# A change to a kernel

A Trainium2 kernel in Tile. Each change is traced through the code before it is run; then its result is given, and at the end why.

## The inputs

From the reference program:

~~~python
kernel_name = 'mk_recurrent_d1_jaxref_r2_63b9a3'
_drawn_inputs = setup_inputs
def setup_inputs(seed: int=0):
    np.random.seed(seed)
    _w = jnp.asarray
    def _L0_attn_setup():
        import jax, jax.numpy as jnp
        import numpy as np
        import math
        B, L, D, N = (8, 2048, 512, 16)
        key = jax.random.key(seed)
        k1, k2, k3, k4, k5, k6 = jax.random.split(key, 6)
        return {'x': jax.random.normal(k1, (B, L, D), dtype=jnp.float32), 'delta': jax.random.normal(k2, (D, N, 1), dtype=jnp.float32), 'alpha': jax.random.normal(k3, (D, N, 1), dtype=jnp.float32), 'beta': jax.random.normal(k4, (D, N, 1), dtype=jnp.float32), 'gamma': jax.random.normal(k5, (D, N), dtype=jnp.float32), 'omega': jax.random.normal(k6, (D,), dtype=jnp.float32)}
    _L0_attn_in = _L0_attn_setup()
    def _L0_ffn_setup():
        import jax, jax.numpy as jnp
        import numpy as np
        D_MODEL = 512
        NUM_EXPERTS = 8
        TOP_K = 2
        key = jax.random.key(seed)
        ks = jax.random.split(key, 5)
        scale = 1.0 / np.sqrt(D_MODEL)
        x = jax.random.normal(ks[0], (4, 1024, D_MODEL), dtype=jnp.float32)
        We = jax.random.uniform(ks[1], (NUM_EXPERTS, D_MODEL, D_MODEL), jnp.float32, -scale, scale)
        be = jax.random.uniform(ks[2], (NUM_EXPERTS, D_MODEL), jnp.float32, -scale, scale)
        Wg = jax.random.uniform(ks[3], (NUM_EXPERTS, D_MODEL), jnp.float32, -scale, scale)
        bg = jax.random.uniform(ks[4], (NUM_EXPERTS,), jnp.float32, -scale, scale)
        return {'x': x, 'We': We, 'be': be, 'Wg': Wg, 'bg': bg}
    _L0_ffn_in = _L0_ffn_setup()
    _d = {'L0_attn_x': _L0_attn_in['x'], 'L0_attn_delta': _L0_attn_in['delta'], 'L0_attn_alpha': _L0_attn_in['alpha'], 'L0_attn_beta': _L0_attn_in['beta'], 'L0_attn_gamma': _L0_attn_in['gamma'], 'L0_attn_omega': _L0_attn_in['omega'], 'L0_ffn_We': _L0_ffn_in['We'], 'L0_ffn_be': _L0_ffn_in['be'], 'L0_ffn_Wg': _L0_ffn_in['Wg'], 'L0_ffn_bg': _L0_ffn_in['bg']}
    _x0 = _d['L0_attn_x']
    _d['L0_attn_x'] = jax.random.normal(jax.random.fold_in(jax.random.key(seed), 1), (2, 4096, 512), dtype=_x0.dtype)
    del _x0
    return _d
def setup_inputs(seed=0):
    import zlib
    import numpy as np
    out = dict(_drawn_inputs(seed))
    spreads = {}
    factors = {'L0_ffn_be': 4.592}
    for name, (base, spread) in spreads.items():
        noise = np.random.default_rng([zlib.crc32(name.encode()), seed]).standard_normal(out[name].shape)
        drawn = base * np.exp(spread * noise) if base else spread * noise
        out[name] = jnp.asarray(drawn.astype(out[name].dtype))
    for name, factor in factors.items():
        out[name] = (out[name] * factor).astype(out[name].dtype)
    return out
~~~

## The kernel

This version passes the check below. Lines that stand in the diff are not repeated here, as marked.

~~~python
from contextlib import ExitStack
import concourse.bass as bass
import concourse.tile as tile
from concourse import mybir
from concourse.masks import make_identity
from concourse._compat import with_exitstack
FP = mybir.dt.float32
BF = mybir.dt.bfloat16
U32 = mybir.dt.uint32
I32 = mybir.dt.int32
AF = mybir.ActivationFunctionType
ALU = mybir.AluOpType
AX = mybir.AxisListType
# ... lines 14 to 21 stand in the diff
    tc: tile.TileContext,
    x: bass.AP,
    x_rev: bass.AP,
    params: bass.AP,
    omega: bass.AP,
    w_e: bass.AP,
    b_e: bass.AP,
    w_g: bass.AP,
    b_g: bass.AP,
    out: bass.AP,
    n_batch: int,
):
    nc = tc.nc
    C, _, D = x_rev.shape
    T = C * P
    NE = w_e.shape[0]
    KD = D // P
    N = params.shape[2] * P // D
    GD = P // N
    G = D // GD
    CB = C // n_batch
    NT = C + NE - 1
    QD = D // 4
    GQ = QD // GD
# ... lines 46 to 56 stand in the diff
    o_idx = [const.tile([P, NT], U32, name=f"o_idx{r}") for r in range(2)]
# ... lines 58 to 64 stand in the diff
        return ap.to_broadcast(list(shape))
    with ExitStack() as ab:
        abc = ab.enter_context(tc.tile_pool(name="ab_const", bufs=1))
        xn = big[:, 0:4, :].rearrange("p i (c d) -> p c i d", d=QD)
        xs = [big[:, i, :].rearrange("p (c d) -> p d c", d=QD) for i in range(4)]
        steps = abc.tile([P, P + 1], FP)
        carry = abc.tile([P, NP * n_batch, CB], FP)
        lnq = abc.tile([P, G], FP)
        q_chunk = abc.tile([P, G], FP)
        coef_p = abc.tile([P, G, NP], FP)
        stats = abc.tile([P, C, 4], FP)
# ... lines 76 to 82 stand in the diff
            steps, pattern=[[1, P + 1]], base=0, channel_multiplier=0,
            allow_small_or_imprecise_dtypes=True,
        )
        with ExitStack() as ph0:
            su = ph0.enter_context(tc.tile_pool(name="setup", bufs=1))
            xtp = ph0.enter_context(tc.tile_pool(name="xnT", bufs=2))
            ps_t = ph0.enter_context(tc.tile_pool(name="ps_t", bufs=3, space=PSUM))
            ps_k = ph0.enter_context(tc.tile_pool(name="ps_k", bufs=1, space=PSUM))
            ps_g = ph0.enter_context(tc.tile_pool(name="ps_g", bufs=2, space=PSUM))
            def late(i, n, m):
                return big[:, i, (C - n) * QD : (C - n) * QD + m]
            LC = 4
# ... lines 95 to 101 stand in the diff
            wg_sb = su.tile([P, KD, 32], FP)
            nc.gpsimd.memset(wg_sb, 0.0)
            nc.sync.dma_start(out=par, in_=params)
            nc.sync.dma_start(out=om, in_=omega)
            nc.sync.dma_start(out=wg_sb[:, :, 0:NE], in_=w_g)
            nc.sync.dma_start(out=gate_b, in_=b_g.to_broadcast([P, NE]))
            pa = su.tile([P, 2, G], FP)
            q = su.tile([P, G], FP)
            coef = su.tile([P, G], FP)
            nc.scalar.activation(pa, par[:, 0:2, :], AF.Sigmoid)
            nc.vector.tensor_mul(q, pa[:, 0, :], pa[:, 1, :])
            nc.vector.tensor_scalar(q, q, -1.0, 1.0, ALU.mult, ALU.add)
            nc.scalar.activation(lnq, q, AF.Ln)
            nc.vector.tensor_mul(coef, pa[:, 0, :], par[:, 2, :])
            nc.vector.scalar_tensor_tensor(
                coef, par[:, 3, :], float(N) ** -0.5, coef, ALU.mult, ALU.mult
            )
            own = su.tile([P, GD], FP)
            nc.gpsimd.memset(own, 1.0)
            nc.gpsimd.affine_select(
                out=own, in_=own, compare_op=ALU.is_ge, fill=0.0,
                base=0, pattern=[[-N, GD]], channel_multiplier=1,
            )
            nc.gpsimd.affine_select(
                out=own, in_=own, compare_op=ALU.is_ge, fill=0.0,
                base=N - 1, pattern=[[N, GD]], channel_multiplier=-1,
            )
            nc.gpsimd.memset(coef_w, 0.0)
            for a in range(NR):
                nc.gpsimd.tensor_tensor(
                    coef_w.rearrange("p (b a) j -> p a b j", a=NR)[:, a, :, a * GD : (a + 1) * GD],
                    bc(own.unsqueeze(1), P, G // NR, GD),
                    bc(coef.rearrange("p (b a) -> p a b", a=NR)[:, a, :].unsqueeze(2), P, G // NR, GD),
                    ALU.mult,
                )
            nc.gpsimd.memset(kp, 0.0)
            k_ps = ps_k.tile([P, KD, P], FP)
            for dt in range(KD):
                for h in range(2):
                    ex = ex_b[h].rearrange("p (j a t) -> p j a t", j=NR, a=2)
                    rates = lnq.rearrange("p (k j a) -> p k j a", k=KD, j=NR)[
                        :, dt, :, 2 * h : 2 * h + 2
                    ]
                    nc.gpsimd.tensor_tensor(
                        ex, bc(steps[:, 0:P].unsqueeze(1).unsqueeze(1), P, NR, 2, P),
                        bc(rates.unsqueeze(3), P, NR, 2, P), ALU.mult,
                    )
                    flat = ex.rearrange("p j a t -> p (j a t)")
                    nc.scalar.activation(flat, flat, AF.Exp)
                    for a in range(2):
                        for j in range(NR):
                            g = dt * 16 + j * 4 + 2 * h + a
                            nc.tensor.matmul(
                                k_ps[32 * j : 32 * j + 32, dt, :], coef_w[:, g, :], ex[:, j, a, :],
                                start=h == 0 and a == 0, stop=h == 1 and a == 1,
                            )
            nc.vector.tensor_copy(kp[:, :, P - 1 : 2 * P - 1], k_ps)
            nc.vector.tensor_add(kp[:, :, P - 1], kp[:, :, P - 1], om)
            nc.sync.dma_start(out=k_dram.rearrange("(dt p) m -> p dt m", p=P), in_=kp)
            nc.scalar.activation(q_chunk, lnq, AF.Exp, scale=float(P))
            own_p = su.tile([P, NP], FP)
            nc.gpsimd.tensor_add(own_p, own[:, 0:NP], own[:, NP : 2 * NP])
            for i in range(2, NR):
                nc.gpsimd.tensor_add(own_p, own_p, own[:, i * NP : (i + 1) * NP])
            nc.gpsimd.tensor_tensor(
                coef_p, bc(own_p.unsqueeze(1), P, G, NP), bc(coef.unsqueeze(2), P, G, NP), ALU.mult
            )
            nc.gpsimd.memset(carry, 1.0)
            nc.gpsimd.memset(carry[:, :, 0:1], 0.0)
            nc.gpsimd.memset(flip, 0.0)
            nc.gpsimd.affine_select(
                out=flip, in_=flip, compare_op=ALU.not_equal, fill=1.0,
                base=1 - P, pattern=[[1, P]], channel_multiplier=1,
# ... lines 175 to 182 stand in the diff
                    nc.vector.bn_stats(st[:, i, :], xt[:, i, :])
                    nc.vector.bn_aggr(stats[:, c + i, 2:4], st[:, i, :])
                rstd = stats[:, c : c + LC, 3]
                nc.scalar.activation(rstd, rstd, AF.Sqrt, bias=eps)
                nc.vector.reciprocal(rstd, rstd)
                xnT = xnT_b[c // LC % 2].rearrange("p (k c t) -> p k c t", k=KD, c=LC)
                for i in range(LC):
                    engine = nc.gpsimd if i == LC - 1 else nc.vector
                    engine.tensor_scalar(
                        xn[:, c + i, :, :], xt[:, i, :].rearrange("p (i d) -> p i d", d=QD),
                        stats[:, c + i, 2:3], stats[:, c + i, 3:4], ALU.subtract, ALU.mult,
                    )
                    pt = ps_t.tile([P, KD, P], FP, tag="pt")
                    for k in range(KD):
                        nc.tensor.transpose(pt[:, k, :], xn[:, c + i, k, :], ident)
                    nc.scalar.copy(xnT[:, :, i, :], pt)
                lq = ps_g.tile([P, P], FP, tag="lq")
                for k in range(KD):
                    for i in range(LC):
                        nc.tensor.matmul(
                            lq[32 * i : 32 * i + 32, :], wg_sb[:, k, :], xnT[:, k, i, :],
                            start=k == 0, stop=k == KD - 1,
                        )
                lqs = xtp.tile([P, P], FP, tag="lqs")
                nc.scalar.copy(lqs, lq)
                lt = ps_t.tile([P, LC, 32], FP, tag="pt")
                nc.tensor.transpose(lt.rearrange("p c j -> p (c j)"), lqs, ident)
                nc.vector.tensor_add(
# ... lines 211 to 226 stand in the diff
        )
        nc.gpsimd.iota(
# ... lines 229 to 237 stand in the diff
        nc.gpsimd.memset(mask[:, :, 0:1], 0.0)
        nc.gpsimd.memset(ones, 1.0)
        nc.gpsimd.memset(tri, 1.0)
        nc.gpsimd.affine_select(
            out=tri, in_=tri, compare_op=ALU.is_gt, fill=0.0,
            base=0, pattern=[[1, P]], channel_multiplier=-1,
        )
        ohs = [rtile("oh0", None, BF), rtile("oh1", None, BF)]
        tmp = rtile("tmp")
# ... lines 247 to 353 stand in the diff
        def load_toep(g):
# ... lines 355 to 394 stand in the diff
                    P, NS * NP, n_batch, CB - 1,
# ... lines 396 to 411 stand in the diff
            return pys
        def outputs(u, i, pys, toep):
            g = u * NS + i
            for r in range(NR):
                for d in range(NP):
# ... lines 417 to 423 stand in the diff
                        )
# ... lines 425 to 495 stand in the diff
            spare[region] = at + n * width
# ... lines 497 to 519 stand in the diff
            for before in puts:
                tc.declare_no_dep(
                    put.ins, before.ins, reason="each token has one slot: other rows"
                )
            puts.append(put)
        held_e = {}
        def experts_of(r, j, engine):
            n = 4
            key = (r, j // n, engine)
            if key not in held_e:
                j0 = j // n * n
                j1 = min(j0 + n, NT)
                _, held_e[key] = nc.values_load_multi_w_load_instructions(
                    e_idx[r][0:1, j0:j1], engines=[engine], min_val=0, max_val=NE - 1,
                    skip_runtime_bounds_check_because="a count of NE - 1 comparisons",
                )
            return held_e[key][j % n]
        work_list = [(r, j) for r in range(2) for j in range(NT)]
        def x_of(i):
            r, j = work_list[i]
            if r == 1 and j < FIRST:
                return x_b[j]
            return yx_b[i % len(yx_b)][:, D : 2 * D]
        def fetch(i):
            r, j = work_list[i]
            if r == 0 or j < FIRST:
                gather(x_of(i), x, x_idx[r][:, j : j + 1])
            if r == 1:
                gather(sg_b[j % len(sg_b)], s_dram[:, :], x_idx[r][:, j : j + 1])
# ... lines 549 to 632 stand in the diff
):
    import numpy as np
    import concourse.bacc as bacc
    from concourse.bass_utils import run_bass_kernel_spmd
    x = np.asarray(L0_attn_x)
    B, L, D = x.shape
    N = np.asarray(L0_attn_gamma).shape[-1]
    NE = np.asarray(L0_ffn_We).shape[0]
    C, KD = B * L // P, D // P
    def by_state(a):
        return np.asarray(a).reshape(D * N // P, P).T
    arrays = {
        "x": x.reshape(C * P, D),
        "x_rev": x.reshape(C, P, D)[:, ::-1, :],
        "params": np.stack(
            [by_state(a) for a in (L0_attn_delta, L0_attn_alpha, L0_attn_beta, L0_attn_gamma)],
            axis=1,
        ),
        "omega": np.asarray(L0_attn_omega).reshape(KD, P).T,
        "w_e": np.asarray(L0_ffn_We).transpose(0, 2, 1),
        "b_e": np.asarray(L0_ffn_be).reshape(1, NE, D),
        "w_g": np.asarray(L0_ffn_Wg).T.reshape(KD, P, NE).transpose(1, 0, 2),
        "b_g": np.asarray(L0_ffn_bg).reshape(1, NE),
    }
    arrays = {f"in_{k}": np.ascontiguousarray(a) for k, a in arrays.items()}
    nc = bacc.Bacc("TRN2", target_bir_lowering=False, num_devices=1)
    args = [
        nc.dram_tensor(k, a.shape, mybir.dt.from_np(a.dtype), kind="ExternalInput").ap()
        for k, a in arrays.items()
    ]
    args.append(nc.dram_tensor("out_0", (C * P, D), FP, kind="ExternalOutput").ap())
    with tile.TileContext(nc) as tc:
        tile_ssm_then_moe(tc, *args, n_batch=B)
    r = run_bass_kernel_spmd(nc, [arrays], core_ids=[0])
    return r.results[0]["out_0"].reshape(B, L, D)
~~~

## The check

Each version is built for the chip and then run in the instruction-level simulator with its race detector on. The run must end, and the outputs must be finite and agree with the reference within bounds. A version can fail by a data race, a semaphore race, a deadlock, NaN or inf, wrong values, a read of memory that it has not written, or a refusal by the build. The simulator fills memory that was never written with NaN and refuses most reads of bytes that still belong to an earlier tile. Tile gives a tile its slot at its first write; tiles of one tag take their slots in the order in which the code first writes them, while other ready work may be reordered; a deadlock over slots is found when the kernel is built. The race detector takes semaphore waits and drains, with what follows from them, as order. Queue order serves between TensorE's matmuls and transposes, except in the row-tile case below; on another engine it does not order a compute instruction's write after an earlier compute instruction's read, whatever the distance. It also counts as data races, when nothing orders them, two engines on one PSUM bank and 32-partition quadrant, reads included; two matmuls from different row tiles of one tiling mode into one bank and quadrant; and two Pool instructions in which different Q7 cores both read or both write the same 16 partitions, the cores being counted from each operand's start partition. A wait on an engine's compute instruction covers its earlier compute instructions. Most reads of SBUF or PSUM bytes last written under another tensor's name are refused, padding included.

## Change 1, to the kernel above

~~~diff
--- before.py
+++ after.py
@@ -14,8 +14,30 @@
 P = 128
 EPS = 1e-5
 SX = 4
-AHEAD = 5
+AHEAD = 6
 NOWHERE = float(1 << 20)
+class InOrder:
+    def __init__(self, tc):
+        self.tc = tc
+        self.last = {}
+        self.info = mybir.DependencyInfo(
+            mybir.DependencyClass.NoSync, mybir.DependencyReason.SCHED_ONLY
+        )
+        for name in ("tensor", "vector", "scalar", "gpsimd", "sync"):
+            setattr(self, name, InOrderEngine(self, getattr(tc.nc, name)))
+    def follow(self, made):
+        before = self.last.get(made.ins.engine)
+        if before is not None:
+            self.tc.add_manual_dep(made.ins, before.name, self.info, reason="in order")
+        self.last[made.ins.engine] = made.ins
+        return made
+class InOrderEngine:
+    def __init__(self, order, engine):
+        self.order = order
+        self.engine = engine
+    def __getattr__(self, name):
+        make = getattr(self.engine, name)
+        return lambda *args, **kwargs: self.order.follow(make(*args, **kwargs))
 @with_exitstack
 def tile_ssm_then_moe(
     ctx: ExitStack,
@@ -46,11 +68,13 @@
     NR = 4
     NP = GD // NR
     NS = 4
+    TB = 4
     PSUM = bass.MemoryType.PSUM
     const = ctx.enter_context(tc.tile_pool(name="const", bufs=1))
     dram = ctx.enter_context(tc.tile_pool(name="dram", bufs=1, space=bass.MemoryType.DRAM))
     k_dram = dram.tile([D, 2 * P], FP)
     s_dram = dram.tile([T, D + SX], FP)
+    slot_dram = [dram.tile([NT * P, 1], FP, name=f"slot{r}") for r in range(2)]
     yx_dram = dram.tile([T, 2 * D], FP)
     ident = const.tile([P, P], FP)
     x_idx = [const.tile([P, NT], U32, name=f"x_idx{r}") for r in range(2)]
@@ -58,7 +82,8 @@
     e_idx = [const.tile([P, NT], I32, name=f"e_idx{r}") for r in range(2)]
     make_identity(nc, ident)
     eps = const.tile([P, 1], FP)
-    sm = const.tile([P, 4, 12], FP)
+    io = InOrder(tc)
+    sm = const.tile([P, 6, 12], FP)
     nc.gpsimd.memset(eps, EPS)
     big = const.tile([P, 5, QD * C], FP)
     def bc(ap, *shape):
@@ -76,7 +101,7 @@
         gate_b = abc.tile([P, NE], FP)
         flip = abc.tile([P, P], FP)
         logits = abc.tile([P, C, NE], FP)
-        ldk = ab.enter_context(tc.tile_pool(name="toep", bufs=3))
+        ldk = ab.enter_context(tc.tile_pool(name="toep", bufs=TB))
         state = ab.enter_context(tc.tile_pool(name="state", bufs=1))
         work = ab.enter_context(tc.tile_pool(name="ab_work", bufs=2))
         nc.gpsimd.iota(
@@ -95,7 +120,7 @@
             xt_b = [big[:, 4, i * LC * D : (i + 1) * LC * D] for i in range(3)]
             ex_b = [big[:, 4, (3 * LC + 2 * i) * D : (3 * LC + 2 * i + 2) * D] for i in range(2)]
             coef_w = late(0, 16, G * 32).rearrange("p (g j) -> p g j", j=32)
-            xnT_b = [su.tile([P, KD * LC * P], FP, name="xnT"), late(2, 16, KD * LC * P)]
+            xnT_b = [late(2, 16, KD * LC * P), late(3, 16, KD * LC * P)]
             kp = late(1, 8, KD * 2 * P).rearrange("p (k m) -> p k m", k=KD)
             par = su.tile([P, 4, G], FP)
             om = su.tile([P, KD], FP)
@@ -175,8 +200,8 @@
             )
             for c in range(0, C, LC):
                 if c == C - 24:
-                    xnT_b[1] = big[:, 4, 3 * LC * D : 4 * LC * D]
-                xt = xt_b[c // LC % 3].rearrange("p (c d) -> p c d", d=D)
+                    xt_b, xnT_b = xt_b[0:2], [xt_b[2], big[:, 4, 3 * LC * D : 4 * LC * D]]
+                xt = xt_b[c // LC % len(xt_b)].rearrange("p (c d) -> p c d", d=D)
                 nc.sync.dma_start(out=xt, in_=x_rev[c : c + LC].rearrange("c p d -> p c d"))
                 st = xtp.tile([P, LC, 6], FP, tag="st")
                 for i in range(LC):
@@ -211,16 +236,14 @@
                     logits[:, c : c + LC, :], lt[:, :, 0:NE], bc(gate_b.unsqueeze(1), P, LC, NE)
                 )
         rt = ab.enter_context(tc.tile_pool(name="route", bufs=1))
-        rt2 = ab.enter_context(tc.tile_pool(name="route2", bufs=2))
         def rtile(name, shape=None, dt=FP):
             return rt.tile(shape or [P, C, NE], dt, name=name)
         iota_e = rtile("iota_e", [P, NE])
-        iota_s = rtile("iota_s", [P, P], BF)
         iota_f = rtile("iota_f", [P, P])
         mask = rtile("mask", [P, NE, C], BF)
         tri = rtile("tri", [P, P], BF)
         ones = rtile("ones", [P, P], BF)
-        back = rtile("back", [P, 1])
+        token = rtile("token", [P, C])
         nc.gpsimd.iota(
             iota_e, pattern=[[1, NE]], base=-NE, channel_multiplier=0,
             allow_small_or_imprecise_dtypes=True,
@@ -229,9 +252,8 @@
             iota_f, pattern=[[1, P]], base=0, channel_multiplier=0,
             allow_small_or_imprecise_dtypes=True,
         )
-        nc.gpsimd.tensor_copy(iota_s, iota_f)
         nc.gpsimd.iota(
-            back, pattern=[[1, 1]], base=P - 1, channel_multiplier=-1,
+            token, pattern=[[P, C]], base=P - 1, channel_multiplier=-1,
             allow_small_or_imprecise_dtypes=True,
         )
         nc.gpsimd.memset(mask, 1.0)
@@ -247,107 +269,97 @@
         tmp2 = logits
         tops = [rtile("top0", [P, C]), rtile("top1", [P, C])]
         first = rtile("first", [P, C])
-        lo = [rtile(f"lo{r}", [P, C]) for r in range(2)]
-        hi = [rtile(f"hi{r}", [P, C]) for r in range(2)]
-        i32 = rtile("i32", [P, 2, C], I32)
+        slots = [rtile(f"slots{r}", [P, C], U32) for r in range(2)]
         te = rtile("te", [P, 5, NE])
         te_i = rtile("te_i", [P, NE], I32)
-        ef = rtile("ef", [P, 2, NT])
-        ts = rtile("ts", [P, 2, NT])
+        ef = rtile("ef", [P, NT])
+        by_slot = rtile("by_slot", [P, P])
+        nc.gpsimd.memset(ef, NOWHERE)
+        for r in range(2):
+            nc.sync.dma_start(out=slot_dram[r].rearrange("(p j) o -> p (j o)", j=NT), in_=ef)
         def top2():
             for r in range(2):
                 top, oh = tops[r], ohs[r]
-                nc.vector.tensor_reduce(top, logits, AX.X, ALU.max)
-                nc.vector.tensor_tensor(
+                io.vector.tensor_reduce(top, logits, AX.X, ALU.max)
+                io.vector.tensor_tensor(
                     oh, logits, bc(top.unsqueeze(2), P, C, NE), ALU.is_equal
                 )
-                nc.vector.scalar_tensor_tensor(
+                io.vector.scalar_tensor_tensor(
                     tmp, oh, -float(NE), bc(iota_e.unsqueeze(1), P, C, NE), ALU.mult, ALU.add
                 )
-                nc.vector.tensor_reduce(first, tmp, AX.X, ALU.min)
-                nc.vector.tensor_scalar(first, first, float(NE), None, ALU.add)
-                nc.vector.tensor_tensor(
+                io.vector.tensor_reduce(first, tmp, AX.X, ALU.min)
+                io.vector.tensor_scalar(first, first, float(NE), None, ALU.add)
+                io.vector.tensor_tensor(
                     oh, bc(iota_e.unsqueeze(1), P, C, NE), bc(first.unsqueeze(2), P, C, NE),
                     ALU.is_equal,
                 )
                 if r == 0:
-                    nc.vector.scalar_tensor_tensor(
+                    io.vector.scalar_tensor_tensor(
                         logits, oh, -3.0e38, logits, ALU.mult, ALU.add
                     )
-            nc.vector.tensor_sub(first, tops[0], tops[1])
-            nc.scalar.activation(stats[:, :, 0], first, AF.Sigmoid)
-            nc.scalar.activation(stats[:, :, 1], first, AF.Sigmoid, scale=-1.0)
-        def positions(r, ps_r):
-            oh = ohs[r]
-            flat = oh.rearrange("p c e -> p (c e)")
-            pre = ps_r.tile([P, C, NE], FP, tag="rt", name=f"pre{r}")
-            tot = ps_r.tile([P, C, NE], FP, tag="tot", name=f"tot{r}")
-            nc.tensor.matmul(tot.rearrange("p c e -> p (c e)"), ones, flat, start=True, stop=True)
-            nc.tensor.matmul(pre.rearrange("p c e -> p (c e)"), tri, flat, start=True, stop=True)
-            by_e = tmp.rearrange("p c e -> p (c e)").rearrange("p (e c) -> p e c", e=NE)
-            upto = tmp2.rearrange("p c e -> p (c e)").rearrange("p (e c) -> p e c", e=NE)
-            nc.vector.tensor_copy(by_e, tot.rearrange("p c e -> p e c"))
-            nc.vector.tensor_tensor_scan(
+            io.vector.tensor_sub(first, tops[0], tops[1])
+            io.scalar.activation(stats[:, :, 0], first, AF.Sigmoid)
+            io.scalar.activation(stats[:, :, 1], first, AF.Sigmoid, scale=-1.0)
+        by_e = tmp.rearrange("p c e -> p (c e)").rearrange("p (e c) -> p e c", e=NE)
+        upto = tmp2.rearrange("p c e -> p (c e)").rearrange("p (e c) -> p e c", e=NE)
+        def count(r):
+            tot = ps_r.tile([P, C, NE], FP, tag="rt", name=f"tot{r}")
+            io.tensor.matmul(
+                tot.rearrange("p c e -> p (c e)"), ones, ohs[r].rearrange("p c e -> p (c e)"),
+                start=True, stop=True,
+            )
+            io.vector.tensor_copy(by_e, tot.rearrange("p c e -> p e c"))
+            io.vector.tensor_tensor_scan(
                 upto.rearrange("p e c -> p (e c)"), mask.rearrange("p e c -> p (e c)"),
                 by_e.rearrange("p e c -> p (e c)"), 0.0, ALU.mult, ALU.add,
             )
             n_t, ends, starts, one = (te[:, i, :] for i in range(4))
-            nc.vector.tensor_scalar(te_i, upto[:, :, C - 1], float(P - 1), None, ALU.add)
-            nc.vector.tensor_scalar(te_i, te_i, 7, None, ALU.arith_shift_right)
-            nc.vector.tensor_copy(n_t, te_i)
-            nc.vector.memset(one, 1.0)
-            nc.vector.tensor_tensor_scan(ends, one, n_t, 0.0, ALU.mult, ALU.add)
-            nc.vector.tensor_sub(starts, ends, n_t)
-            nc.vector.tensor_scalar(starts, starts, float(P), None, ALU.mult)
-            nc.vector.memset(ef[:, 0, :], 0.0)
+            io.vector.tensor_scalar(te_i, upto[:, :, C - 1], float(P - 1), None, ALU.add)
+            io.vector.tensor_scalar(te_i, te_i, 7, None, ALU.arith_shift_right)
+            io.vector.tensor_copy(n_t, te_i)
+            io.vector.memset(one, 1.0)
+            io.vector.tensor_tensor_scan(ends, one, n_t, 0.0, ALU.mult, ALU.add)
+            io.vector.tensor_sub(starts, ends, n_t)
+            io.vector.tensor_scalar(starts, starts, float(P), None, ALU.mult)
+            io.vector.memset(ef, 0.0)
             for e in range(NE - 1):
-                nc.vector.scalar_tensor_tensor(
-                    ef[:, 0, :], iota_f[:, 0:NT], ends[:, e : e + 1], ef[:, 0, :],
-                    ALU.is_ge, ALU.add,
-                )
-            nc.vector.tensor_copy(e_idx[r], ef[:, 0, :])
-            nc.vector.tensor_sub(upto, upto, by_e)
-            nc.vector.tensor_add(upto, upto, bc(starts.unsqueeze(2), P, NE, C))
-            nc.vector.tensor_add(tmp, pre, upto.rearrange("p e c -> p c e"))
-            nc.vector.tensor_mul(tmp, tmp, oh)
-            nc.vector.tensor_reduce(first, tmp, AX.X, ALU.add)
-            nc.vector.tensor_copy(i32[:, 0, :], first)
-            nc.vector.tensor_scalar(i32[:, 1, :], i32[:, 0, :], 127, None, ALU.bitwise_and)
-            nc.vector.tensor_copy(lo[r], i32[:, 1, :])
-            nc.vector.tensor_scalar(i32[:, 1, :], i32[:, 0, :], 7, None, ALU.arith_shift_right)
-            nc.vector.tensor_copy(hi[r], i32[:, 1, :])
-        def table_step(r, c, tab):
-            at = rt2.tile([P, P], BF, tag="at")
-            nc.vector.tensor_scalar(at, iota_s, lo[r][:, c : c + 1], None, ALU.is_equal)
-            val = rt2.tile([P, 2, NT], BF, tag="val")
-            vals = [float(c + 1), back]
-            for f in range(2):
-                nc.vector.tensor_scalar(
-                    val[:, f, :], iota_s[:, 0:NT], hi[r][:, c : c + 1], vals[f],
-                    ALU.is_equal, ALU.mult,
-                )
-            nc.tensor.matmul(
-                tab.rearrange("p f j -> p (f j)"), at,
-                val.rearrange("p f j -> p (f j)"), start=c == 0, stop=c == C - 1,
-            )
-        def table_end(r, tab):
-            nc.vector.tensor_copy(ts, tab)
-            row, none = ef[:, 0, :], ef[:, 1, :]
-            nc.vector.scalar_tensor_tensor(
-                row, ts[:, 0, :], float(P), ts[:, 1, :], ALU.mult, ALU.add
-            )
-            nc.vector.tensor_scalar(
-                x_idx[r], row, float(-P), 0.0, ALU.add, ALU.max
-            )
-            nc.vector.tensor_scalar(
-                none, ts[:, 0, :], 0.0, NOWHERE + P, ALU.is_equal, ALU.mult
-            )
-            nc.vector.scalar_tensor_tensor(
-                o_idx[r], row, float(-P), none, ALU.add, ALU.add
-            )
+                io.vector.scalar_tensor_tensor(
+                    ef, iota_f[:, 0:NT], ends[:, e : e + 1], ef, ALU.is_ge, ALU.add
+                )
+            io.vector.tensor_copy(e_idx[r], ef)
+            io.vector.tensor_sub(upto, upto, by_e)
+            io.vector.tensor_add(upto, upto, bc(starts.unsqueeze(2), P, NE, C))
+        def place(r):
+            pre = ps_r.tile([P, C, NE], FP, tag="rt", name=f"pre{r}")
+            io.tensor.matmul(
+                pre.rearrange("p c e -> p (c e)"), tri, ohs[r].rearrange("p c e -> p (c e)"),
+                start=True, stop=True,
+            )
+            io.vector.tensor_add(tmp, pre, upto.rearrange("p e c -> p c e"))
+            io.vector.tensor_mul(tmp, tmp, ohs[r])
+            io.vector.tensor_reduce(first, tmp, AX.X, ALU.add)
+            io.vector.tensor_copy(slots[r], first)
+        kept = {0: [], 1: []}
+        def tell(r, c):
+            put = io.gpsimd.indirect_dma_start(
+                out=slot_dram[r][:, :],
+                out_offset=bass.IndirectOffsetOnAxis(ap=slots[r][:, c : c + 1], axis=0),
+                in_=token[:, c : c + 1], in_offset=None, bounds_check=NT * P - 1, oob_is_err=False,
+            )
+            for before in kept[r]:
+                tc.declare_no_dep(put.ins, before.ins, reason="each token has its own slot")
+            kept[r].append(put)
+        def read_slots(r):
+            io.sync.dma_start(
+                out=by_slot[0:NT, :], in_=slot_dram[r].rearrange("(j p) o -> j (p o)", p=P)
+            )
+        def index(r):
+            ts = ps_r.tile([P, NT], FP, tag="rt", name=f"ts{r}")
+            io.tensor.transpose(ts, by_slot[0:NT, :], ident[0:NT, 0:NT])
+            io.vector.tensor_copy(o_idx[r], ts)
+            io.vector.tensor_scalar(x_idx[r], ts, float(T - 1), None, ALU.min)
         ps_w = ab.enter_context(tc.tile_pool(name="ps_w", bufs=1, space=PSUM))
-        ps_h = ab.enter_context(tc.tile_pool(name="ps_h", bufs=1, space=PSUM))
-        ps_y = ab.enter_context(tc.tile_pool(name="ps_y", bufs=NR, space=PSUM))
+        ps_y = ab.enter_context(tc.tile_pool(name="ps_y", bufs=NR + 2, space=PSUM))
         ps_r = ab.enter_context(tc.tile_pool(name="ps_r", bufs=1, space=PSUM))
         adds = state.tile([P, NS * NP, n_batch, CB], FP)
         nc.gpsimd.memset(adds[:, :, :, 0:1], 0.0)
@@ -355,40 +367,45 @@
             chans = slice(g * GD, (g + 1) * GD)
             toep = ldk.tile([P, GD, P], FP, tag="toep")
             src = k_dram[chans, 0:P]
-            nc.sync.dma_start(
+            io.sync.dma_start(
                 out=toep,
                 in_=bass.AP(src.tensor, src.offset, [[1, P], [2 * P, GD], [1, P]]),
             )
             return toep
-        def states(u):
+        def powers_of(u):
             gs = slice(u * NS, (u + 1) * NS)
             powers = work.tile([P, NS, P + 1], FP, tag="powers")
-            nc.gpsimd.tensor_tensor(
+            io.gpsimd.tensor_tensor(
                 powers, bc(steps.unsqueeze(1), P, NS, P + 1),
                 bc(lnq[:, gs].unsqueeze(2), P, NS, P + 1), ALU.mult,
             )
-            nc.scalar.activation(powers, powers, AF.Exp)
+            io.scalar.activation(powers, powers, AF.Exp)
             decay = work.tile([P, NS, NP * C], FP, tag="decay", bufs=1)
-            nc.gpsimd.tensor_tensor(
+            io.gpsimd.tensor_tensor(
                 decay, bc(carry.rearrange("p s c -> p (s c)").unsqueeze(1), P, NS, NP * C),
                 bc(q_chunk[:, gs].unsqueeze(2), P, NS, NP * C), ALU.mult,
             )
-            pw = ps_w.tile([P, NS, P], FP)
+            return powers, decay
+        def turn_powers(u, powers):
+            pw = ps_w.tile([P, NS, P], FP, tag="hw")
             for i in range(NS):
-                nc.tensor.transpose(pw[:, i, :], powers[:, i, 0:P], ident)
+                io.tensor.transpose(pw[:, i, :], powers[:, i, 0:P], ident)
             w = work.tile([P, NS, P], FP, tag="w", bufs=1)
-            nc.vector.tensor_copy(w, pw)
-            ph = ps_h.tile([P, NS, NP, C], FP)
+            io.vector.tensor_copy(w, pw)
+            return w
+        def states(u, w, decay):
+            gs = slice(u * NS, (u + 1) * NS)
+            ph = ps_w.tile([P, NS, NP, C], FP, tag="hw")
             for i in range(NS):
                 g = u * NS + i
                 for r in range(NR):
                     at = g % GQ * GD + r * NP
-                    nc.tensor.matmul(
+                    io.tensor.matmul(
                         ph[32 * r : 32 * r + 32, i, :, :], w[:, i, 32 * r : 32 * r + 32],
                         xs[g // GQ][:, at : at + NP, :], start=True, stop=True,
                     )
             by_seq = ph.rearrange("p i d (b c) -> p (i d) b c", b=n_batch)
-            nc.vector.tensor_mul(
+            io.vector.tensor_mul(
                 adds[:, :, :, 1:CB], by_seq[:, :, :, 0 : CB - 1],
                 bc(
                     coef_p[:, gs, :].rearrange("p g d -> p (g d)").unsqueeze(2).unsqueeze(3),
@@ -396,16 +413,16 @@
                 ),
             )
             s = work.tile([P, NS, NP, C], FP, tag="s")
-            nc.vector.tensor_tensor_scan(
+            io.vector.tensor_tensor_scan(
                 s.rearrange("p i d c -> p (i d c)"), decay.rearrange("p i c -> p (i c)"),
                 adds.rearrange("p d b c -> p (d b c)"), 0.0, ALU.mult, ALU.add,
             )
-            return powers, s
+            return s
         def outputs_begin(u, powers, s):
             pys = [ps_y.tile([P, NS, NP, C], FP, tag="py", name=f"py{r}") for r in range(NR)]
             for i in range(NS):
                 for r in range(NR):
-                    nc.tensor.matmul(
+                    io.tensor.matmul(
                         pys[r][:, i, :, :], powers[32 * r : 32 * r + 32, i, 1 : P + 1],
                         s[32 * r : 32 * r + 32, i, :, :], start=i == 0, stop=False,
                     )
@@ -417,7 +434,7 @@
                     ch = r * NP + d
                     for h in range(2):
                         half = slice(h * P // 2, (h + 1) * P // 2)
-                        nc.tensor.matmul(
+                        io.tensor.matmul(
                             pys[r][half, i, d, :], toep[:, ch, half],
                             xs[g // GQ][:, g % GQ * GD + ch, :],
                             start=False, stop=i == NS - 1 and d == NP - 1,
@@ -425,71 +442,89 @@
         def outputs_end(u, sq, pys):
             to = sq.rearrange("p c (s i r d) -> p s r i d c", i=NS, r=NR, d=NP)
             for r in range(NR):
-                nc.scalar.copy(to[:, u * NS % GQ // NS, r], pys[r])
+                copy = io.scalar.copy if r < NR - 1 else io.vector.tensor_copy
+                copy(to[:, u * NS % GQ // NS, r], pys[r])
         def keep_stats():
             ps = ps_r.tile([P, C, 4], FP, tag="rt", name="ps_stats")
-            nc.tensor.matmul(
+            io.tensor.matmul(
                 ps.rearrange("p c v -> p (c v)"), flip, stats.rearrange("p c v -> p (c v)"),
                 start=True, stop=True,
             )
             sf = tmp.rearrange("p c e -> p (c e)")[:, 0 : 4 * C].rearrange("p (c v) -> p c v", v=4)
-            nc.vector.tensor_copy(sf, ps)
-            nc.sync.dma_start(
+            io.vector.tensor_copy(sf, ps)
+            io.sync.dma_start(
                 out=s_dram[:, D : D + 4].rearrange("(c p) v -> p c v", p=P), in_=sf
             )
-        todo = []
-        tabs = {}
-        def open_table(r):
-            tabs[r] = ps_r.tile([P, 2, NT], FP, tag="tot", name=f"tab{r}")
-        todo.append([top2])
-        todo.append([lambda: positions(0, ps_r)])
-        todo.append([keep_stats])
-        todo.append([lambda: open_table(0)])
-        for c in range(0, C, 4):
-            todo.append([lambda c=c, i=i: table_step(0, c + i, tabs[0]) for i in range(4)])
-        todo.append([lambda: table_end(0, tabs[0])])
-        todo.append([lambda: positions(1, ps_r)])
-        todo.append([lambda: open_table(1)])
-        for c in range(0, C, 4):
-            todo.append([lambda c=c, i=i: table_step(1, c + i, tabs[1]) for i in range(4)])
-        todo.append([lambda: table_end(1, tabs[1])])
         w_all = big[:, 1:3, :].rearrange("p i (e k d) -> p (i e) k d", k=KD, d=D)
-        def load_experts(half):
-            for e in range(half * NE // 2, (half + 1) * NE // 2):
-                nc.sync.dma_start(out=w_all[:, e], in_=w_e[e].rearrange("(k p) h -> p k h", p=P))
-        held = states(0)
-        sq = None
+        def load_expert(e, half):
+            ks = slice(half * KD // 2, (half + 1) * KD // 2)
+            io.sync.dma_start(
+                out=w_all[:, e, ks], in_=w_e[e].rearrange("(k p) h -> p k h", p=P)[:, ks]
+            )
+        NC = 8
+        def store(qi, part):
+            cs = slice(part * C // NC, (part + 1) * C // NC)
+            io.sync.dma_start(
+                out=s_dram[:, D * qi // 4 : D * (qi + 1) // 4].rearrange(
+                    "(c p) d -> p c d", p=P
+                )[:, cs],
+                in_=sq_of(qi)[:, cs],
+            )
+        def sq_of(qi):
+            return big[:, (4, 0, 4, 0)[qi], :].rearrange("p (c d) -> p c d", d=QD)
+        between = {}
+        def at(n, f, *args):
+            between.setdefault(n, []).append((f, args))
+        at(0, top2)
+        for r in range(2):
+            at(3 + 4 * r, count, r)
+            at(5 + 4 * r, place, r)
+            for c in range(C):
+                at(6 + 22 * r + c // 3, tell, r, c)
+            at(31 + 22 * r, read_slots, r)
+            at(35 + 22 * r, index, r)
+        at(12, keep_stats)
+        for e in range(NE):
+            for half in range(2):
+                at(GQ * 2 + 1 + 4 * e + 2 * half, load_expert, e, half)
+        for qi in range(3):
+            for part in range(NC):
+                at(GQ * (qi + 1) + 2 + part, store, qi, part)
+        toeps = {g: load_toep(g) for g in range(TB - 1)}
+        powers, decay, s_in = {}, {}, {}
+        for u in range(2):
+            powers[u], decay[u] = powers_of(u)
+            s_in[u] = states(u, turn_powers(u, powers[u]), decay[u])
         for u in range(G // NS):
-            if u * NS % GQ == 0:
-                qi = u * NS // GQ
-                sq = big[:, (4, 0, 4, 0)[qi], :].rearrange("p (c d) -> p c d", d=QD)
-                if qi >= 2:
-                    load_experts(qi - 2)
-            ahead = states(u + 1) if (u + 1) * NS < G else None
-            pys = outputs_begin(u, *held)
+            pys = outputs_begin(u, powers.pop(u), s_in.pop(u))
+            ahead = u + 2 if (u + 2) * NS < G else None
             for i in range(NS):
-                toep = load_toep(u * NS + i)
-                if todo:
-                    for f in todo.pop(0):
-                        f()
-                outputs(u, i, pys, toep)
-            outputs_end(u, sq, pys)
-            held = ahead
-            if (u + 1) * NS % GQ == 0:
-                nc.sync.dma_start(
-                    out=s_dram[:, qi * QD : (qi + 1) * QD].rearrange("(c p) d -> p c d", p=P),
-                    in_=sq,
-                )
-        while todo:
-            for f in todo.pop(0):
-                f()
+                g = u * NS + i
+                if g + TB - 1 < G:
+                    toeps[g + TB - 1] = load_toep(g + TB - 1)
+                if ahead and i == 0:
+                    powers[ahead], decay[ahead] = powers_of(ahead)
+                if ahead and i == 2:
+                    w = turn_powers(ahead, powers[ahead])
+                outputs(u, i, pys, toeps.pop(g))
+                for f, args in between.pop(g, []):
+                    f(*args)
+            if ahead:
+                s_in[ahead] = states(ahead, w, decay[ahead])
+            outputs_end(u, sq_of(u * NS // GQ), pys)
+        assert not between, between
+        io.sync.dma_start(
+            out=big[:, 4, 0 : NE * D].rearrange("p (e d) -> p e d", d=D),
+            in_=b_e.to_broadcast([P, NE, D]),
+        )
+        for part in range(NC):
+            store(3, part)
     with ExitStack() as cc:
         mp = cc.enter_context(tc.tile_pool(name="more", bufs=1))
         ps_t = cc.enter_context(tc.tile_pool(name="ps_t2", bufs=2, space=PSUM))
         ps_e = cc.enter_context(tc.tile_pool(name="ps_e", bufs=4, space=PSUM))
         w_sb = big[:, 1:3, :].rearrange("p i (e k d) -> p (i e) k d", k=KD, d=D)
         be_sb = big[:, 4, 0 : NE * D].rearrange("p (e d) -> p e d", d=D)
-        nc.sync.dma_start(out=be_sb, in_=b_e.to_broadcast([P, NE, D]))
         spare = {4: NE * D, 3: 0, 0: 0}
         def buffers(n, region, width):
             at = spare[region]
@@ -497,23 +532,24 @@
             assert spare[region] <= QD * C
             return [big[:, region, at + i * width : at + (i + 1) * width] for i in range(n)]
         FIRST = AHEAD + 1
-        xn_b = buffers(2, 4, D) + buffers(1, 3, D)
-        xnT_b = buffers(2, 4, D) + buffers(1, 3, D)
-        yx_b = buffers(2, 4, 2 * D) + buffers(4, 3, 2 * D)
-        yx_b += [mp.tile([P, 2 * D], FP, name=f"yx{i}") for i in range(3)]
-        sg_b = buffers(5, 3, D + SX) + [mp.tile([P, D + SX], FP, name=f"sg{i}") for i in range(3)]
+        def more(n, width, name):
+            return [mp.tile([P, width], FP, name=f"{name}{i}") for i in range(n)]
+        xn_b = buffers(2, 4, D) + more(1, D, "xn")
+        xnT_b = buffers(2, 4, D) + more(2, D, "xnT")
+        yx_b = buffers(2, 4, 2 * D) + buffers(5, 3, 2 * D) + more(4, 2 * D, "yx")
+        sg_b = buffers(4, 3, D + SX) + more(6, D + SX, "sg")
         y_b = buffers(4, 0, D)
-        g_b = buffers(4, 0, D)
+        g_b = buffers(3, 0, D)
         o_b = buffers(4, 0, D)
-        x_b = buffers(4, 0, D) + [mp.tile([P, D], FP, name=f"x{i}") for i in range(FIRST - 4)]
+        x_b = buffers(5, 0, D) + more(FIRST - 5, D, "x")
         def gather(to, of, idx):
-            nc.gpsimd.indirect_dma_start(
+            io.gpsimd.indirect_dma_start(
                 out=to, out_offset=None, in_=of,
                 in_offset=bass.IndirectOffsetOnAxis(ap=idx, axis=0),
             )
         puts = []
         def scatter(to, r, j, of):
-            put = nc.gpsimd.indirect_dma_start(
+            put = io.gpsimd.indirect_dma_start(
                 out=to, out_offset=bass.IndirectOffsetOnAxis(ap=o_idx[r][:, j : j + 1], axis=0),
                 in_=of, in_offset=None, bounds_check=T - 1, oob_is_err=False,
             )
@@ -549,84 +585,114 @@
         def fetch_first(i):
             r, j = work_list[i]
             gather(yx_b[i % len(yx_b)], yx_dram[:, :], x_idx[r][:, j : j + 1])
+        def mean_of(i):
+            m = sm[:, i % 6, :]
+            io.vector.bn_stats(m[:, 0:6], x_of(i))
+            io.vector.bn_aggr(m[:, 6:8], m[:, 0:6])
+            io.scalar.activation(m[:, 8:9], m[:, 7:8], AF.Sqrt, bias=eps)
         def normalise(i):
             r, j = work_list[i]
             if r == 0:
-                m = sm[:, i % 4, :]
-                nc.vector.bn_stats(m[:, 0:6], x_of(i))
-                nc.vector.bn_aggr(m[:, 6:8], m[:, 0:6])
-                nc.scalar.activation(m[:, 8:9], m[:, 7:8], AF.Sqrt, bias=eps)
-                nc.vector.reciprocal(m[:, 8:9], m[:, 8:9])
+                m = sm[:, i % 6, :]
+                io.vector.reciprocal(m[:, 8:9], m[:, 8:9])
                 mean, rstd = m[:, 6:7], m[:, 8:9]
             else:
                 sg = sg_b[j % len(sg_b)]
                 mean, rstd = sg[:, D + 2 : D + 3], sg[:, D + 3 : D + 4]
-            nc.vector.tensor_scalar(
+            io.vector.tensor_scalar(
                 xn_b[i % len(xn_b)], x_of(i), mean, rstd, ALU.subtract, ALU.mult
             )
         def turn(i):
             xn = xn_b[i % len(xn_b)]
             pt = ps_t.tile([P, KD, P], FP)
             for k in range(KD):
-                nc.tensor.transpose(pt[:, k, :], xn[:, k * P : (k + 1) * P], ident)
-            nc.scalar.copy(xnT_b[i % len(xnT_b)], pt.rearrange("p k t -> p (k t)"))
+                io.tensor.transpose(pt[:, k, :], xn[:, k * P : (k + 1) * P], ident)
+            io.scalar.copy(xnT_b[i % len(xnT_b)], pt.rearrange("p k t -> p (k t)"))
         def expert(i):
             r, j = work_list[i]
             e = experts_of(r, j, mybir.EngineType.PE)
             xnT = xnT_b[i % len(xnT_b)]
             pe = ps_e.tile([P, D], FP, tag="pe")
             for k in range(KD):
-                nc.tensor.matmul(
+                io.tensor.matmul(
                     pe, xnT[:, k * P : (k + 1) * P],
                     w_sb[:, bass.ds(e, 1), k, :].rearrange("p e d -> p (e d)"),
                     start=k == 0, stop=k == KD - 1,
                 )
             return pe
-        def combine(i, pe):
+        def bias_of(i):
             r, j = work_list[i]
             e = experts_of(r, j, mybir.EngineType.DVE)
-            be = be_sb[:, bass.ds(e, 1), :].rearrange("p e d -> p (e d)")
+            return be_sb[:, bass.ds(e, 1), :].rearrange("p e d -> p (e d)")
+        def weights_of(i):
+            sg = sg_b[work_list[i][1] % len(sg_b)]
+            return sg[:, D : D + 1], sg[:, D + 1 : D + 2]
+        def end_first(i, pe):
+            r, j = work_list[i]
             yx = yx_b[i % len(yx_b)]
-            if r == 0:
-                nc.vector.tensor_add(yx[:, 0:D], pe, be)
-                scatter(yx_dram[:, :], r, j, yx)
-                return
-            sg = sg_b[j % len(sg_b)]
-            w1, w2 = sg[:, D : D + 1], sg[:, D + 1 : D + 2]
+            io.vector.tensor_add(yx[:, 0:D], pe, bias_of(i))
+            scatter(yx_dram[:, :], r, j, yx)
+        def take_first(i):
+            w1, w2 = weights_of(i)
+            io.scalar.activation(
+                y_b[i % len(y_b)], yx_b[i % len(yx_b)][:, 0:D], AF.Copy, scale=w1
+            )
+        def add_bias(i):
+            w1, w2 = weights_of(i)
             y = y_b[i % len(y_b)]
-            nc.scalar.activation(y, yx[:, 0:D], AF.Copy, scale=w1)
-            nc.vector.scalar_tensor_tensor(y, be, w2, y, ALU.mult, ALU.add)
-            nc.vector.scalar_tensor_tensor(y, pe, w2, y, ALU.mult, ALU.add)
-            nc.scalar.activation(g_b[i % len(g_b)], y, AF.Silu)
+            io.vector.scalar_tensor_tensor(y, bias_of(i), w2, y, ALU.mult, ALU.add)
+        def add_expert(i, pe):
+            w1, w2 = weights_of(i)
+            y = y_b[i % len(y_b)]
+            io.vector.scalar_tensor_tensor(y, pe, w2, y, ALU.mult, ALU.add)
+            io.scalar.activation(g_b[i % len(g_b)], y, AF.Silu)
         def put_out(i):
             r, j = work_list[i]
             g, o = g_b[i % len(g_b)], o_b[i % len(o_b)]
-            nc.vector.tensor_mul(g, g, sg_b[j % len(sg_b)][:, 0:D])
-            nc.vector.tensor_add(o, g, yx_b[i % len(yx_b)][:, D : 2 * D])
+            io.vector.tensor_mul(g, g, sg_b[j % len(sg_b)][:, 0:D])
+            io.vector.tensor_add(o, g, yx_b[i % len(yx_b)][:, D : 2 * D])
             scatter(out, r, j, o)
         n = len(work_list)
         for i in range(AHEAD):
             fetch(i)
-        for i in range(2):
+        for i in range(3):
+            mean_of(i)
             normalise(i)
-        turn(0)
-        for i, (r, j) in enumerate(work_list):
-            if i == NT:
-                for ii in range(NT, NT + AHEAD):
-                    fetch_first(ii)
+            if i < 2:
+                turn(i)
+        held = None
+        for i in range(n + 1):
+            r = work_list[i][0] if i < n else 1
+            ended = work_list[i - 1][0] if i else None
             if i + AHEAD < n:
                 fetch(i + AHEAD)
-                if i >= NT:
-                    fetch_first(i + AHEAD)
+            if i + 3 < NT:
+                mean_of(i + 3)
+            if ended == 0:
+                end_first(i - 1, held)
+            if i == NT:
+                for ii in range(NT, NT + AHEAD + 1):
+                    fetch_first(ii)
+            elif i > NT and i + AHEAD < n:
+                fetch_first(i + AHEAD)
+            if ended == 1:
+                add_expert(i - 1, held)
+            if i + 3 < n:
+                normalise(i + 3)
             if i + 2 < n:
-                normalise(i + 2)
-            if i + 1 < n:
-                turn(i + 1)
-            pe = expert(i)
-            combine(i, pe)
-            if i > NT:
+                turn(i + 2)
+            if i < n:
+                pe = expert(i)
+            if i >= NT:
+                if i == NT:
+                    take_first(i)
+                if i < n:
+                    add_bias(i)
+                if i + 1 < n:
+                    take_first(i + 1)
+            if ended == 1:
                 put_out(i - 1)
-        put_out(n - 1)
+            held = pe
 def kernel(
     L0_attn_x, L0_attn_delta, L0_attn_alpha, L0_attn_beta, L0_attn_gamma, L0_attn_omega,
     L0_ffn_We, L0_ffn_be, L0_ffn_Wg, L0_ffn_bg,
~~~

### Trace

1. Hunks in order.
- `AHEAD` 6, so `FIRST` = 7. `InOrder` chains each engine's instructions with NoSync edges.
- `TB` = 4, `slot_dram`, `sm` [P,6,12], toep pool at 4 slots.
- `xnT_b` moves wholly inside `big`, and `xt_b` is cut to two buffers at `c == C - 24`.
- `rt2`, `iota_s`, `back`, `lo`, `hi`, `i32`, `ts` go. `token`, `slots`, `by_slot` come.
- Routing becomes `count`, `place`, `tell`, `read_slots`, `index`.
- `ps_h` goes, `ps_y` gets 6 slots, tag "hw" is shared by `pw` and `ph`.
- `states` splits in three, with a look-ahead of two trips.
- `outputs_end` sends r=3 to VectorE.
- A `between` schedule is added, and the `b_e` load moves.
- The expert buffers and expert loop are rebuilt.

2. Sizes: C=64, T=8192, NE=8, KD=4, N=16, GD=8, G=64, CB=32, NT=71, QD=128, GQ=16, NR=4, NP=2, NS=4. There are 16 trips of u, and u+2 exists up to u=13.

3. PSUM: "hw" 1 bank (`pw` 4×128, `ph` 4×2×64 = 512 fp32), "py" 6, "rt" 1 (64×8 = 512; `ts` 71). The total is 8 banks, which fits.

4. The direction of the edge. The line is `add_manual_dep(made.ins, before.name, self.info, ...)`. The first argument is the instruction receiving the edge and the second names the one it follows, which fits the new instruction waiting on the earlier one. The body of the call is not printed. The trace takes each engine's `io.` instructions as held in code order.

5. Tags with look-ahead. The prologue is `for u in range(2): powers[u], decay[u] = powers_of(u); s_in[u] = states(...)`.
- "decay" has `bufs=1`. decay(0) is last read by the scan in states(0), before decay(1) is written. In the loop, decay(u+2) is written at i=0 of trip u, and decay(u+1) was read by states(u+1) at the end of trip u−1. One slot is enough.
- "w" has `bufs=1`. w(u+2) is written at i=2 and read by states(u+2) in the same trip.
- "powers" has 2 slots. powers(u) is last read in `outputs_begin(u)`, which comes before `powers_of(u+2)`. powers(u+1) holds the other slot.
- "s" has 2 slots. s(u) is released by `outputs_begin(u)`, and s(u+2) is written later in trip u.
- "hw" runs pw, copy to w, ph, `tensor_mul`, next pw. Each release precedes the next write in code order.

6. "py" has 6 slots. `outputs_begin(u+1)` writes py0 and py1 into free slots, and py2 waits for the copies of `outputs_end(u)`. Those copies wait on TensorE's `outputs(u,3)`, which is earlier in TensorE order, so no cycle forms. Each `pys[r]` is read by one engine only.

7. toep: the prologue loads g=0..2. At step g the load of g+3 takes the slot of g−1, which `outputs(g−1)` released. The last load is g+3=63.

8. Setup, offsets in `big`. `late(2,16,2048)` covers chunks 48..63 of region 2, and `late(3,16,…)` the same in region 3.
- These are first overwritten by `xn` at c=48. The switch at `c == C - 24` = 40 comes before that.
- Before the switch, c=28, 32, 36 use xt slots 1, 2, 0. After it, c=40 uses slot 0 and c=44 uses slot 1.
- `xnT_b[0]` becomes `xt_b[2]` (the right side is evaluated first), last read as xt at c=32. `xnT_b[1]` covers 6144..8192, the `ex_b` bytes, as the old line also placed it.
- Everything is under the name `big`, and each buffer is written before it is read.

9. `ef`: the memset to `NOWHERE` is followed by two DMAs that fill all 71×128 rows of `slot_dram`. `io.vector.memset(ef, 0.0)` at g=3 is a tracked write after those reads.

10. Shared scratch by step.
- top2 (g=0) uses `tmp`, `first` and `logits`.
- count(0) at 3 writes `by_e` in `tmp` and `upto` in `logits`. place(0) at 5 reads `upto` and overwrites `tmp`.
- count(1) is at 7 and place(1) at 9. keep_stats at 12 reuses `tmp` after both.
- The "rt" tiles are each read inside the function that writes them.

11. Slots. Position = starts + earlier chunks + `pre` (strictly earlier partitions), so it is unique per token and below the sum of n_t×128 ≤ 71×128.
- `token[p,c]` = 127 − p + 128c, the row of `x` for the reversed chunk, exact in fp32.
- `tell(0,c)` runs at g=6..27, `read_slots(0)` at 31, `index(0)` at 35. For r=1 they run at 28..49, 53 and 57.
- `declare_no_dep` joins only put with put, so the fill and the read stay tracked against each put.
- Row j×128+p lands at `by_slot[j,p]`, and the fp32 transpose gives `ts[p,j]`.
- Empty slots give `o_idx` = 2^20, which `bounds_check=T - 1` drops, and `x_idx` = 8191, a valid row.
- The fill uses the view "(p j)", but every value is the same.

12. Regions of `big` against the schedule.
- store(0) reads region 4 at g=18..25, after the writes of u=0..3. Region 4 is rewritten from `outputs_end(8)`, after g=35.
- store(1) reads region 0 at 34..41, and it is rewritten from u=12. Region 0 as `xs[0]` is last read at g=15, before `outputs_end(4)`.
- store(2) is at 50..57.
- `load_expert` runs at 33+4e+2·half. For e=0..3 (region 1) that is 33..47, with `xs[1]` last read at g=31. For e=4..7 (region 2) it is 49..63, with `xs[2]` last read at g=47. states(11) runs in trip 9.
- The largest key is 63, so `assert not between` holds.
- The `b_e` load overwrites region 4 after store(2). store(3) reads region 0.

13. Expert buffers, in floats of 8192.
- Region 4: 4096+1024+1024+2048 = 8192.
- Region 3: 5120+4×516 = 7184.
- Region 0: 16×512 = 8192. The asserts hold.

SBUF in the expert phase: `big` 163840 B. `more` adds xn 2048, xnT 4096, yx 16384, sg about 12480 and x 4096, for 39104. `const` extras are about 2600. The total is about 205550 B against about 212,800, leaving about 7.3 KB.

In the first phase, toep (+4096), `by_slot` and the small tiles are partly offset by the removed tiles; the dropped 8 KiB `xnT` was in the setup pool, which closes before the route pool opens. The full sum is not formed here.

14. Expert loop, n=142, with 11 yx, 10 sg, 3 xn, 4 xnT, 4 y and 7 x buffers.
- fetch(i+6) writes yx[(i+6)%11], last held by item i−5, which was scattered at trip i−4.
- normalise(i+3) overwrites xn[i%3], which was turned at trip i−2.
- `sm` slot (i+3)%6 is written and consumed within the trip. `mean_of` covers every item below 71.
- Items 71..77 (j<7) read `x_b`, fetched at trips 65..71. They are normalised from trip 68 with sg fetched earlier.
- At i=71, end_first(70) comes before fetch_first(71..77). Their slots 5..10 and 0 avoid item 70's slot 4.
- At i=72, fetch_first(78) runs. Item 78 (j=7) reads yx and is normalised at trip 75.
- sg(j+6) is written at trip j and reuses the slot of j−4, last read by put_out at trip j−3.
- y(i+1) is written while y(i) is live, which takes 2 of 4 buffers.
- At i=142, only add_expert(141) and put_out(141) run. `pe` has at most two tiles live in 4 slots.

The result is w1·y0 + w2·(be + pe), the same formula as before.

15. Weighing. No slot cycle, early overwrite or unwritten read follows from the printed lines. The riskiest new access is `read_slots` after 64 unordered scatters per table. It is closed by the tracked dependence on `slot_dram`, since `declare_no_dep` covers put pairs only. The remaining doubts are SBUF space in the first phase and the sense of the manual edge. The forecast is a pass.

Verdict before the run: it passes the check (chance of passing: 68 in 100).

### Result

The version failed with a data race.

~~~text
RaceCondition: Single-core race (core 0)
READ(slot0_62) without proper synchronization with prior op WRITE(slot0_62) that updates DMASW1_49 to 256, but this READ only waited on DMASW1_49 >= 240. Both are SDMA packets (numbered per (queue, engine) ring, over the whole run, in the order their producers registered them): prior is packet #121 on SWDGE queue 0 (qPoolDynamic) engine 0; current is packets on HWDGE queue of SP (qSPDynamicHW) engines 0 (#67 on engine 0): different DMA queues, and nothing but a waited semaphore orders packets across queues. Remedy: wait the earlier DMA's semaphore before issuing the later one.
Prior Instruction I-2407 :  PL DMACopy wait:S[DMASW1_49]>=240 out=[dt.float32@slot0_62_set:[[1, 9088], [1, 1]]] in=[dt.float32@token_1245_set+54:[[64, 128], [1, 1]], dt.uint32@slots0_1260_set+54:[[64, 128], [1, 1]], R[Pool_val_9087_2405]] queue=qPoolDynamic mode=Copy oob_is_err=False cce_op=AluOpType.bypass single_packet=False ant_dge_precooked=False  update:S[DMASW1_49]+=16
Current Instruction I-2653 :  SP DMACopy wait:S[DMASW3_49]>=128 out=[dt.float32@by_slot_1265_set:[[128, 71], [1, 128]]] in=[dt.float32@slot0_62_set:[[128, 71], [1, 128]]] queue=qSPDynamicHW mode=Copy oob_is_err=True cce_op=AluOpType.bypass single_packet=False ant_dge_precooked=True  update:S[DMAHW3_49]+=16
~~~

## Trying a fix

Step 11 takes the fill and the read as tracked against each put, and step 15 leans on that. The message refutes it. The prior is the `tell` of r=0 with c=54 (`token`+54, `slots0`+54), which brings DMASW1_49 to 256. The SP read into `by_slot` carries a wait on another lane, DMASW3_49 >= 128, and of lane 1 only 240 is covered.

~~~diff
--- before.py
+++ after.py
@@ -340,14 +340,10 @@
             io.vector.tensor_reduce(first, tmp, AX.X, ALU.add)
             io.vector.tensor_copy(slots[r], first)
-        kept = {0: [], 1: []}
         def tell(r, c):
-            put = io.gpsimd.indirect_dma_start(
+            io.gpsimd.indirect_dma_start(
                 out=slot_dram[r][:, :],
                 out_offset=bass.IndirectOffsetOnAxis(ap=slots[r][:, c : c + 1], axis=0),
                 in_=token[:, c : c + 1], in_offset=None, bounds_check=NT * P - 1, oob_is_err=False,
             )
-            for before in kept[r]:
-                tc.declare_no_dep(put.ins, before.ins, reason="each token has its own slot")
-            kept[r].append(put)
         def read_slots(r):
             io.sync.dma_start(
@@ -554,5 +550,5 @@
                 in_=of, in_offset=None, bounds_check=T - 1, oob_is_err=False,
             )
-            for before in puts:
+            for before in puts if r == 1 else []:
                 tc.declare_no_dep(
                     put.ins, before.ins, reason="each token has one slot: other rows"
~~~

Without the declaration each put to a `slot_dram` table waits for the put before it, so waiting for the last put covers all 64. The same holds for the 71 scatters to `yx_dram`, which `fetch_first` reads back; the scatters to `out`, which nothing reads, stay unordered. No tile or byte is added, and the waits point only backward in Pool order. What remains is a second fault that this one hid, in the later expert loop or in the `big` reuse. Chance of passing: 77 in 100.

The patched version passed the check.

The run confirms that ordering the puts closes the race; the patched version was not run on a chip. The cure adds more order than needed: only `read_slots` must wait for all 64 puts of a table, yet now each put waits for the one before, so their overlap is given up. Waits from the read itself would be narrower. The `yx_dram` hunk has the same pattern, but the kernel before the change declared the same for these scatters and passed. The try says that the message refutes step 11 on the fill and the read; it refutes only the part about the read, and reports nothing about the fill.

## Why change 1 failed

`tell` calls `tc.declare_no_dep(put.ins, before.ins, ...)` for every pair of its 64 puts, so a put no longer waits for the put before it. In the check, a wait for one put then need not cover the others. The message shows the result: the read was issued without a wait that covers the put of c=54. The passing run bears this out, since for `slot_dram` the patch does nothing but leave the puts chained. Which writers Tile took as the read's sources is not printed.

The deciding rule is in the message and agrees with the Trainium skill page "DMA: Bandwidth & Descriptors": only a waited completion semaphore orders a DMA behind the one whose bytes it reads. The `InOrder` edges are NoSync and stay within one engine; the read is on SP, the puts on Pool.

Before the change these lines had no such hazard: the tables were summed by matmuls into a PSUM tile and copied by VectorE, with no scatter to DRAM.

Whether a chip would read too early was not run. If a row had not yet landed, it would still hold `NOWHERE`, and that token's scatter would be dropped by the bounds check.

The trace in hindsight. Step 11 stood on the fault and closed it without a line: "`declare_no_dep` joins only put with put, so the fill and the read stay tracked against each put." Step 15 repeated it: "closed by the tracked dependence on `slot_dram`". The assumption was that a later reader waits on all 64 writers once their write-after-write chain is removed. No printed line gives that wait. `read_slots` holds one `io.sync.dma_start`, and `follow` adds only a NoSync edge. The steps between `tell` ending at g=27 and `read_slots` at 31 are distance in the code, not completion.

The counts in steps 3, 11, 12 and 13 that were redone hold: 8 banks, `tell` at 6..27 and 28..49, regions of 8192, 7184 and 8192 floats. The doubts about SBUF space and the edge's direction came to nothing, since the patched version keeps those lines and passed.

To carry over. When a change adds several DMA writes to one tensor and unlinks them with `declare_no_dep`, find what makes each later reader of those bytes wait, directly or through other waits, for the completion of every one of those writes. NoSync edges and distance in the schedule do not supply that wait.
